# A change to a kernel

A Trainium2 kernel in raw Bass. Each change is traced through the code before it is run; then its result is given, and at the end why.

## The inputs

From the reference program:

~~~python
kernel_name = 'mk_sandwich_d2_jaxref_r8_d471f6'
~~~

The reference program's inputs, by name, type and shape:

~~~text
L0_attn_x: float32 [2, 1024, 128]
L0_attn_Wq: float32 [128, 128]
L0_attn_Wk: float32 [128, 128]
L0_attn_Wv: float32 [128, 128]
L0_attn_Wproj: float32 [128, 128]
L0_attn_bproj: float32 [128]
L0_attn_Wpre: float32 [128, 128]
L0_attn_bpre: float32 [128]
L0_attn_pi: float32 [1]
L0_ffn_router_weight: float32 [8, 128]
L0_ffn_ff_pre_act_weight: float32 [8, 512, 128]
L0_ffn_gate_weight: float32 [8, 512, 128]
L0_ffn_ff_post_act_weight: float32 [8, 128, 512]
L1_attn_Wq: float32 [128, 128]
L1_attn_Wk: float32 [32, 128]
L1_attn_Wv: float32 [32, 128]
L1_attn_Wo: float32 [128, 128]
L1_attn_E: float32 [255, 8]
L1_ffn_fc1_A: float32 [32, 128, 64]
L1_ffn_fc1_B: float32 [32, 64, 512]
L1_ffn_fc2_A: float32 [32, 512, 64]
L1_ffn_fc2_B: float32 [32, 64, 128]
L1_ffn_fc1_logits: float32 [32]
L1_ffn_fc2_logits: float32 [32]
~~~

## The kernel

This version passes the check below. Parts that the changes do not touch are left out, as marked.

~~~python
from contextlib import ExitStack, contextmanager
import concourse.bass as bass
from concourse import mybir
from concourse.alu_op_type import AluOpType as ALU
P = 128
B, N, C = 2, 1024, 128
TOK = B * N
NT = TOK // P
QT_N = N // P
H, DH = 16, 8
SPLIT = 3
KR = SPLIT * SPLIT * DH
# ... lines 13 to 15 left out
CH = 512
# ... lines 17 to 24 left out
REL = 3 * P
# ... lines 26 to 36 left out
class Chain:
    def __init__(self, eng, sem):
        self.eng, self.sem, self.n = eng, sem, 0
    def __call__(self, ins):
        self.n += 1
        ins.then_inc(self.sem, 1)
        self.eng.wait_ge(self.sem, self.n)
class Phase:
    def __init__(self, nc, tag):
        self.nc, self.tag, self.ctx, self.sems = nc, tag, ExitStack(), []
    def sb(self, name, shape, dt=F32):
        return self.ctx.enter_context(self.nc.sbuf_tensor(f"{self.tag}_{name}", shape, dt))
    def pb(self, name, shape, dt=F32):
        return self.ctx.enter_context(self.nc.psum_tensor(f"{self.tag}_{name}", shape, dt))
    def sem(self, name):
        s = self.nc.alloc_semaphore(f"{self.tag}_{name}")
        self.sems.append(s)
        return s
@contextmanager
def phase(nc, tag):
    ph = Phase(nc, tag)
# ... lines 58 to 63 left out
def layer_norm(nc, tag, src, dst=None, add_to=None):
    with phase(nc, tag) as ph:
# ... lines 66 to 68 left out
        s_var, s_std, s_own = ph.sem("var"), ph.sem("std"), ph.sem("own")
# ... lines 70 to 92 left out
def query_rows(eng, QT, qd, j, hs):
    src = qd.rearrange("i (d h) n -> (i d) (h n)", d=DH)[:, hs.start * N:hs.stop * N]
    return eng.dma_start(QT[j * SPLIT * DH:(j + 1) * SPLIT * DH, hs, :].rearrange("p h n -> p (h n)"), src)
def key_rows(eng, KT, kd, j, i, vs, nv):
    src = kd[j, 0:nv * DH, :].rearrange("(d v) n -> d (v n)", d=DH)[:, vs.start * N:vs.stop * N]
    r = (j * SPLIT + i) * DH
    return eng.dma_start(KT[r:r + DH, vs, :].rearrange("p v n -> p (v n)"), src)
def project(nc, tag, b, xn, wq, wk, wv, QT, KT, V, idf, qd, kd, s_near, s_rest, scale, far=None, pre=None, logits=None,
# ... lines 101 to 105 left out
    HN = N // 2
    with phase(nc, tag) as ph:
        xT = ph.sb("xT", [P, N])
        qp, kp = parts or (ph.sb("qp", [P, SPLIT, N], BF16), ph.sb("kp", [P, SPLIT, N], BF16))
        qparts, kparts = [qp[:, i, :] for i in range(SPLIT)], [kp[:, i, :] for i in range(SPLIT)]
        rq, rk = ph.sb("rq", [P, 2, HN]), ph.sb("rk", [P, 2, HN])
        psT = ph.pb("psT", [P, 2, HN])
# ... lines 113 to 115 left out
        (s_t, s_xT, s_q, s_k, s_v, s_pm, s_pre, s_l, s_even, s_odd, s_one) = (
            ph.sem(n) for n in "t xT q k v pm pre l even odd one".split())
        s_qhi, s_qr, s_qmid, s_qlo, s_khi, s_kr, s_kmid, s_klo = (ph.sem(n) for n in "qhi qr qmid qlo khi kr kmid klo".split())
        s_qd, s_kd = (s_parts, s_parts) if s_parts else (ph.sem("qd"), ph.sem("kd"))
        half = lambda c: slice(c * HN, (c + 1) * HN)
        with nc.Block() as block:
            @block.tensor
            def _(pe):
                for n in range(QT_N):
                    last = nc.tensor.transpose(psT[:, n // 4, (n % 4) * P:(n % 4 + 1) * P], xn[:, b * QT_N + n, :], idf[:])
# ... lines 126 to 131 left out
                if pre:
                    for c in range(2):
                        nc.tensor.matmul(psT[:, c, :], pre[0][:], xT[:, half(c)], start=True, stop=True).then_inc(s_pm, 1)
# ... lines 135 to 138 left out
                if pre:
                    negpi, L = logits
                    pe.wait_ge(s_pre, 2)
                    for t in range(QT_N):
                        for c in range(2):
                            if t:
                                pe.wait_ge(s_odd if c else s_even, t)
                            nc.tensor.matmul(psT[:, c, :], pre[2][:, t * P:(t + 1) * P], pre[2][:, half(c)], start=True, stop=True).then_inc(s_l, 1)
            @block.scalar
            def _(act):
                a = nc.scalar.activation
                for c in range(2):
                    act.wait_ge(s_t, c + 1)
                    a(xT[:, half(c)], psT[:, c, :], ACT.Copy).then_inc(s_xT, 1)
                for c in range(2):
                    act.wait_ge(s_q, c + 1)
                    a(qparts[0][:, half(c)], psQ[:, c, :], ACT.Copy, scale=scale).then_inc(s_qhi, 1)
                    act.wait_ge(s_k, c + 1)
                    if far is None:
                        a(kparts[0][0:kr, half(c)], psK[0:kr, c, :], ACT.Copy).then_inc(s_khi, 1)
# ... lines 159 to 161 left out
                    a(qparts[1][:, half(c)], rq[:, c, :], ACT.Copy).then_inc(s_qmid, 1)
                    act.wait_ge(s_kr, c + 1)
                    a(kparts[1][0:kr, half(c)], rk[0:kr, c, :], ACT.Copy).then_inc(s_kmid, 1)
                if pre:
                    for c in range(2):
                        act.wait_ge(s_pm, c + 1)
                        a(pre[2][:, half(c)], psT[:, c, :], ACT.Silu, bias=pre[1][:, 0:1]).then_inc(s_pre, 1)
                    negpi, L = logits
                    for t in range(QT_N):
                        act.wait_ge(s_l, 2 * t + 1)
                        a(L[:, t, 0:HN], psT[:, 0, :], ACT.Copy, scale=negpi[:, 0:1]).then_inc(s_even, 1)
            @block.vector
            def _(dve):
# ... lines 175 to 192 left out
                if pre:
                    negpi, L = logits
                    for t in range(QT_N):
                        dve.wait_ge(s_l, 2 * t + 2)
                        v.tensor_scalar(L[:, t, HN:N], psT[:, 1, :], negpi[:, 0:1], None, ALU.mult).then_inc(s_odd, 1)
# ... lines 198 to 202 left out
            def _(sp):
                def q_rows(i, hs, done):
                    query_rows(sp, QT, qd, i, hs).then_inc(done, 16)
                def k_rows(j, vs, done):
                    for i in range(SPLIT):
                        key_rows(sp, KT, kd, j, i, vs, nv).then_inc(done, 16)
                if earlier:
                    for j in range(SPLIT):
                        query_rows(sp, earlier[0], earlier[2], j, near[1]).then_inc(s_rest, 16)
                        for i in range(SPLIT):
# ... lines 213 to 218 left out
                if s_near:
                    sp.wait_ge(s_qd, 16 * SPLIT)
                    for i in range(SPLIT):
                        q_rows(i, near[0], s_near)
                    sp.wait_ge(s_kd, 16 * SPLIT)
                    for i in range(SPLIT):
                        k_rows(i, knear[0], s_near)
                if far is None:
                    for i in range(SPLIT):
                        q_rows(i, near[1], s_rest)
                        k_rows(i, knear[1], s_rest)
def attend_quads(nc, tag, b, QT, KT, V, L, attn, con, s_near, s_rest):
    QUADS, J, GRP = H // 4, 4, 4
    NTILE = QT_N * J
    W = DH + 1
    idf, fold = con["idf"], con["fold4"]
    with phase(nc, tag) as ph:
# ... lines 236 to 240 left out
        Os = ph.sb("Os", [P, GRP * P])
        rz = ph.sb("rz", [P, GRP, J])
        psS = ph.pb("psS", [P, 2, N])
        psT = ph.pb("psT", [P, 2, N // 2])
        psO = ph.pb("psO", [P, GRP * P])
        psF = ph.pb("psF", [P, GRP, P])
        (s_s, s_z, s_sub, s_t, s_exp, s_pv, s_vh, s_os, s_f, s_rz, s_div, s_clear) = (
            ph.sem(n) for n in "s z sub t exp pv vh os f rz div clear".split())
        with nc.Block() as block:
            @block.tensor
            def _(pe):
                def scores(hq, i, v):
# ... lines 253 to 258 left out
                    last.then_inc(s_s, 1)
                def values(hq, qt, first):
                    g = hq * QT_N + qt
                    pe.wait_ge(s_exp, (g + 1) * J * 2)
                    if qt == 0:
                        pe.wait_ge(s_vh, hq + 1)
                    if qt == GRP or (qt == 0 and not first):
                        pe.wait_ge(s_os, hq * 2 + qt // GRP)
                    for kt in range(QT_N):
                        for j in range(J):
                            last = nc.tensor.matmul(psO[32 * j:32 * j + 32, (qt % GRP) * P:(qt % GRP + 1) * P], Vh[:, kt, j, :],
                                                    Pt[:, qt % 2, j, kt * P:(kt + 1) * P], start=kt == 0, stop=kt == QT_N - 1)
                    last.then_inc(s_pv, 1)
                def to_rows(hq, o, first=False):
                    pe.wait_ge(s_os, hq * 2 + (o + 1))
                    if not first:
                        pe.wait_ge(s_div, hq * 2 + o)
                    for t in range(GRP):
                        last = nc.tensor.matmul(psF[:, t, 0:J * W], Os[:, t * P:(t + 1) * P], fold[:], start=True, stop=True)
                    last.then_inc(s_f, 1)
                def quad(hq, first=False, final=False):
                    for i in range(NTILE):
                        u = hq * NTILE + i
                        qt, j = i // J, i % J
                        pe.wait_ge(s_sub, u + 1)
                        for half in range(2):
                            if not (first and i == 0):
                                pe.wait_ge(s_exp, u * 2 + (half - 1))
                            for k in range(4):
                                kt = half * 4 + k
                                last = nc.tensor.transpose(psT[:, half, k * P:(k + 1) * P], Z[:, j, kt * P:(kt + 1) * P], idf[:])
# ... lines 290 to 292 left out
                        elif not final:
                            if first and i + 3 == NTILE:
                                pe.wait_ge(s_rest, 16 * (SPLIT + SPLIT * SPLIT))
# ... lines 296 to 304 left out
                pe.wait_ge(s_near, 16 * (SPLIT + SPLIT * SPLIT))
# ... lines 306 to 314 left out
            def _(dve):
                def divide(hq, o):
                    dve.wait_ge(s_f, hq * 2 + (o + 1))
                    rows = psF[:, :, 0:J * W].rearrange("p t (j d) -> p t j d", d=W)
                    nc.vector.reciprocal(rz[:], rows[:, :, :, DH]).then_inc(s_rz, 1)
                    dve.wait_ge(s_rz, hq * 2 + (o + 1))
                    out = attn[:, b * QT_N + o * GRP:b * QT_N + (o + 1) * GRP, bass.ts(hq, J * DH)]
                    nc.vector.tensor_tensor(out.rearrange("p t (j d) -> p t j d", d=DH), rows[:, :, :, 0:DH],
                                            spread(rz[:].unsqueeze(3), [P, GRP, J, DH]), ALU.mult).then_inc(s_div, 1)
                def quad(hq, first=False):
                    for i in range(NTILE):
                        u = hq * NTILE + i
                        qt, j = i // J, i % J
                        dve.wait_ge(s_s, u + 1)
# ... lines 329 to 331 left out
                        if qt == 5 and j == 3:
                            divide(hq, 0)
                        if qt == 1 and j == 3 and not first:
                            divide(hq - 1, 1)
                quad(0, first=True)
                with dve.Fori(1, QUADS) as hq:
                    quad(hq)
                divide(QUADS - 1, 1)
            @block.gpsimd
            def _(pool):
                nc.gpsimd.memset(Vh[:], 0.0).then_inc(s_clear, 1)
                pool.wait_ge(s_clear, 1)
                def quad(hq, first=False):
                    for i in range(NTILE):
                        j = i % J
                        pool.wait_ge(s_z, hq * NTILE + (i + 1))
                        nc.gpsimd.tensor_tensor(touch[:, 2, j:j + 1], m[:, j:j + 1], m[:, j:j + 1], ALU.add)
                        nc.gpsimd.tensor_scalar(Z[:, j, :], Z[:, j, :], -1.0, m[:, j:j + 1], ALU.mult, ALU.add).then_inc(s_sub, 1)
                        if i == 4:
                            if not first:
                                pool.wait_ge(s_pv, hq * QT_N)
                                nc.gpsimd.tensor_tensor(touch[:, 1, 0:1], Vh[:, 0, 0, 31:32], Vh[:, 0, 0, 31:32], ALU.add)
                            nc.gpsimd.tensor_copy(Vh[:, :, :, 0:W], V[:, :, bass.ds(hq * J, J), :]).then_inc(s_vh, 1)
                quad(0, first=True)
                with pool.Fori(1, QUADS) as hq:
                    quad(hq)
            @block.scalar
            def _(act):
                def copy_out(hq, o, first=False):
                    act.wait_ge(s_pv, hq * QT_N + (o + 1) * GRP)
                    if not first:
                        act.wait_ge(s_f, hq * 2 + o)
                    nc.scalar.activation(Os[:], psO[:], ACT.Copy).then_inc(s_os, 1)
                def quad(hq, first=False):
                    for i in range(NTILE):
                        u = hq * NTILE + i
                        qt, j = i // J, i % J
                        if qt == 5 and j == 0:
                            copy_out(hq, 0, first)
                        if qt == 1 and j == 0 and not first:
                            copy_out(hq - 1, 1)
                        if j == 0 and not (first and qt < 2):
                            act.wait_ge(s_pv, hq * QT_N + (qt - 1))
                        for half in range(2):
                            act.wait_ge(s_t, u * 2 + (half + 1))
                            nc.scalar.activation(Pt[:, qt % 2, j, half * (N // 2):(half + 1) * (N // 2)], psT[:, half, :], ACT.Exp).then_inc(s_exp, 1)
                quad(0, first=True)
                with act.Fori(1, QUADS) as hq:
                    quad(hq)
                copy_out(QUADS - 1, 1)
def attend_direct(nc, tag, QT, KT, V, attn, con, EBT, scratch, qd, kd, s_near, s_rest, s_parts):
    PB, J, GRP = (H // 4) * QT_N, 4, 4
    GROUPS = B * PB
    NQ, NK = SPLIT * H // J, SPLIT * SPLIT
    TILES = GROUPS * J
    W, BW, KM = DH + 1, 3 * P, KR + SPLIT
    ZR, AR, PR, RR = 3, 8, 6, 3
    idf, idb, fold = con["idf"], con["idb"], con["fold4"]
    lo = lambda qt: max(qt - 1, 0) * P
    hi = lambda qt: min(qt + 2, QT_N) * P
    band = lambda qt: [kt for kt in range(QT_N) if lo(qt) <= kt * P < hi(qt)]
    off = lambda qt: [kt for kt in range(QT_N) if kt not in band(qt)]
    order = lambda qt: band(qt) + off(qt)
    unit_item = lambda G, i: G * 13 + i + i // 2 + (1 if i >= 4 else 0)
    rel_item = lambda G, j: G * 13 + (2, 5, 9, 12)[j]
    extra_item = lambda G: G * 13 + 6
    def pieces(qt):
        found, at = [], 0
        for var, k0, k1 in ((1, lo(qt), N), (0, 0, lo(qt))):
            while k0 < k1:
                width = min(k1 - k0, 512 - at % 512)
                found.append((var, k0, width, at))
                k0, at = k0 + width, at + width
        return found
    with phase(nc, tag) as ph:
        rows = ph.sb("rows", [P, 4, REL])
        A = ph.sb("A", [P, AR, BW])
        Zb = ph.sb("Zb", [P, ZR, J, BW])
        mm = ph.sb("mm", [P, AR, 2])
        m = ph.sb("m", [P, ZR, J])
        neg = ph.sb("neg", [P, ZR, J])
        left = ph.sb("left", [P, J])
        mp = ph.sb("mp", [P, ZR, SPLIT, J], BF16)
        mr = ph.sb("mr", [P, 2, P], BF16)
        Pt = ph.sb("Pt", [P, PR, J * P])
# ... lines 417 to 427 stand in the diff
        s_one, s_load = ph.sem("one"), ph.sem("load")
        with nc.Block() as block:
            @block.tensor
            def _(pe):
                held = {}
                def take(n, user):
                    kind, count = held.get(n % RR, ("", 0))
                    held[n % RR] = user
                    if kind == "unit":
                        pe.wait_ge(s_exp, count)
                    if kind == "rel":
                        pe.wait_ge(s_rows, count)
                    if kind == "extra":
                        G = count
# ... lines 442 to 448 stand in the diff
                    if u == 0:
                        pe.wait_ge(s_near, 16 * (SPLIT + SPLIT * SPLIT))
                    if G == QT_N and j == 0:
                        pe.wait_ge(s_rest, 16 * (SPLIT + SPLIT * SPLIT))
                    if G == PB and j == 0:
                        pe.wait_ge(s_load, 16 * (NQ + NK))
                    out = take(rel_item(G - 3, j), ("rel", u + 1))
                    nc.tensor.matmul(out[:, 0:REL], QT[0:KR, b, hq * J + j, qt * P:(qt + 1) * P], EBT[0:KR, 0:REL], start=True, stop=True).then_inc(s_rel, 1)
                def scores(G, j, part):
                    u, b, hq, qt = G * J + j, G // PB, G % PB // QT_N, G % QT_N
                    if part == 0 and u >= 2:
                        pe.wait_ge(s_h, u - 1)
                    var, k0, width, at = pieces(qt)[part]
                    ins = nc.tensor.matmul(psS[:, u % 2, at:at + width], QT[0:KR, b, hq * J + j, qt * P:(qt + 1) * P],
                                           KT[0:KR, b, hq * 2 + var, k0:k0 + width], start=True, stop=True)
                    if part == len(pieces(qt)) - 1:
                        ins.then_inc(s_s, 1)
                def unit(G, i, ahead):
                    b, hq, qt = G // PB, G % PB // QT_N, G % QT_N
                    kt = order(qt)[i]
                    out = take(unit_item(G, i), ("unit", G * 8 + i + 1))
                    if kt in band(qt):
                        if i == 0:
                            pe.wait_ge(s_sub, (G + 1) * J)
                        for j in range(J):
                            last = nc.tensor.transpose(out[:, j * P:(j + 1) * P], Zb[:, G % ZR, j, kt * P - lo(qt):(kt + 1) * P - lo(qt)], idf[:])
                            if j == J - 1:
                                last.then_inc(s_u, 1)
                            if j < len(ahead):
                                scores(G + 2, i // 2, ahead[j])
                        return
                    if kt == off(qt)[0]:
                        pe.wait_ge(s_md[G % 2], 48 * (G // 2 + 1))
                    var = 0 if kt * P < lo(qt) else 1
                    nc.tensor.matmul(out, KT[0:KM, b, hq * 2 + var, kt * P:(kt + 1) * P],
                                     QT[0:KM, b, hq * J:(hq + 1) * J, qt * P:(qt + 1) * P], start=True, stop=True).then_inc(s_u, 1)
                    for part in ahead:
                        scores(G + 2, i // 2, part)
                def values(G, i):
                    b, hq, qt = G // PB, G % PB // QT_N, G % QT_N
                    q = G * 8 + i
                    if q == 0:
                        pe.wait_ge(s_vh, B * GKV)
                    if i == 0 and G and G % GRP == 0:
                        pe.wait_ge(s_os, G // GRP)
                    pe.wait_ge(s_exp, q + 1)
                    for j in range(J):
                        last = nc.tensor.matmul(psO[32 * j:32 * j + 32, (qt % GRP) * P:(qt % GRP + 1) * P], Vh[:, b, order(qt)[i], hq, :],
                                                Pt[:, q % PR, j * P:(j + 1) * P], start=i == 0, stop=i == QT_N - 1)
                    last.then_inc(s_pv, 1)
                def turn_max(G, out):
                    pe.wait_ge(s_mp, G + 1)
                    nc.tensor.transpose(out[0:SPLIT * J, 0:P // 2].bitcast(BF16), mp[:, G % ZR].rearrange("p s j -> p (s j)"), idb[:]).then_inc(s_mt, 1)
                def to_rows(c, out):
                    pe.wait_ge(s_os, c + 1)
                    for t in range(GRP):
                        last = nc.tensor.matmul(out[:, 256 + t * 64:256 + t * 64 + J * W], Os[:, t * P:(t + 1) * P], fold[:], start=True, stop=True)
                    last.then_inc(s_f, 1)
                for G in range(-3, GROUPS):
                    for i in range(QT_N):
                        ahead = []
                        if 0 <= G + 2 < GROUPS:
                            n = len(pieces((G + 2) % QT_N))
                            ahead = list(range((n + 1) // 2)) if i % 2 == 0 else list(range((n + 1) // 2, n))
                        if G >= 0:
                            unit(G, i, ahead)
                        else:
                            for part in ahead:
                                scores(G + 2, i // 2, part)
                        if i % 2:
                            if G + 3 < GROUPS:
                                relative(G + 3, i // 2)
                            if i == 1 and G >= 1:
                                values(G - 1, 6)
                                values(G - 1, 7)
                            if i > 1 and G >= 0:
                                values(G, i - 3)
                                values(G, i - 2)
                        if i == 3 and G >= -1:
                            out = take(extra_item(G), ("extra", G))
                            if G % 4 == 1 and G > 4:
                                to_rows(G // 4 - 1, out)
                            if G + 1 < GROUPS:
                                turn_max(G + 1, out)
                values(GROUPS - 1, 6)
                values(GROUPS - 1, 7)
                to_rows(GROUPS // GRP - 1, take(extra_item(GROUPS), ("extra", GROUPS)))
            @block.vector
            def _(dve):
                v = nc.vector
                def tile(G, j):
                    u, qt = G * J + j, G % QT_N
                    width = hi(qt) - lo(qt)
                    dve.wait_ge(s_bias[u % AR], 16 * (u // AR + 1))
                    if G >= ZR and j == 0:
                        dve.wait_ge(s_u, (G - ZR) * 8 + len(band((G - ZR) % QT_N)))
                    dve.wait_ge(s_s, u + 1)
                    v.reduce_max(mm[:, u % AR, 1:2], psS[:, u % 2, width:N], AX)
                    v.tensor_tensor_reduce(out=Zb[:, G % ZR, j, 0:width], in0=psS[:, u % 2, 0:width], in1=A[:, u % AR, 0:width], scale=1.0,
                                           scalar=-3e38, op0=ALU.add, op1=ALU.max, accum_out=mm[:, u % AR, 0:1]).then_inc(s_h, 1)
                def group_max(G):
                    dve.wait_ge(s_h, (G + 1) * J)
                    if G >= ZR:
# ... lines 552 to 570 stand in the diff
                    out = attn[:, b * QT_N + o * GRP:b * QT_N + (o + 1) * GRP, hq * J * DH:(hq + 1) * J * DH]
                    v.tensor_tensor(out.rearrange("p t (j d) -> p t j d", d=DH), got[:, :, :, 0:DH],
                                    spread(rz[:].unsqueeze(3), [P, GRP, J, DH]), ALU.mult).then_inc(s_div, 1)
                for G in range(-2, GROUPS):
                    for j in range(J):
                        if G + 2 < GROUPS:
                            tile(G + 2, j)
                            if j == J - 1:
# ... lines 579 to 591 stand in the diff
                own = Chain(pool, s_small)
                g.memset(Vh[:], 0.0).then_inc(s_clear, 1)
                pool.wait_ge(s_clear, 1)
                for b in range(B):
                    for k in range(GKV):
                        g.tensor_copy(Vh[:, b, :, k, 0:W], V[:, b, :, k, :]).then_inc(s_vh, 1)
                for G in range(GROUPS):
                    qt, z = G % QT_N, G % ZR
                    pool.wait_ge(s_m, G + 1)
                    if G >= ZR:
                        pool.wait_ge(s_mt, G - ZR + 1)
                    own(g.tensor_scalar(neg[:, z, :], m[:, z, :], -1.0, None, ALU.mult))
                    own(g.tensor_copy(mp[:, z, 0, :], neg[:, z, :]))
                    own(g.tensor_tensor(left[:], neg[:, z, :], mp[:, z, 0, :], ALU.subtract))
                    own(g.tensor_copy(mp[:, z, 1, :], left[:]))
                    own(g.tensor_tensor(left[:], left[:], mp[:, z, 1, :], ALU.subtract))
                    g.tensor_copy(mp[:, z, 2, :], left[:]).then_inc(s_mp, 1)
                    pool.wait_ge(s_mp, G + 1)
                    for j in range(J):
                        zb = Zb[:, z, j, 0:hi(qt) - lo(qt)]
                        g.tensor_scalar(zb, zb, 1.0, neg[:, z, j:j + 1], ALU.mult, ALU.add).then_inc(s_sub, 1)
            @block.scalar
            def _(act):
                def gather(G, j):
                    u = G * J + j
                    act.wait_ge(s_rel, u + 1)
# ... lines 618 to 623 stand in the diff
                            q = G * 8 + i
                            act.wait_ge(s_u, q + 1)
                            if q >= PR:
                                act.wait_ge(s_pv, q - PR + 1)
# ... lines 628 to 633 stand in the diff
                             spread(con["ones"][0:SPLIT, :].unsqueeze(1), [SPLIT, B * 2 * GKV * QT_N, P])).then_inc(s_one, 16)
                sp.wait_ge(s_one, 16)
                def store(u):
                    sp.wait_ge(s_rows, u + 1)
                    if u >= QT_N:
                        sp.wait_ge(s_bias[u % AR], 16 * (u // AR))
                    sp.dma_start(scratch[u % QT_N][:, 0:REL], rows[:, u % 4, :]).then_inc(s_wr[u % 4], 16)
                def fetch(u):
                    qt = (u // J) % QT_N
                    sp.wait_ge(s_wr[u % 4], 16 * (u // 4 + 1))
                    if u >= AR:
                        sp.wait_ge(s_h, u - AR + 1)
                    src = scratch[u % QT_N]
                    skew = bass.AP(src.tensor, src.offset + 255 - P * (qt - lo(qt) // P), [[BAND - 1, P], [1, hi(qt) - lo(qt)]])
                    sp.dma_start(A[:, u % AR, 0:hi(qt) - lo(qt)], skew).then_inc(s_bias[u % AR], 16)
                def max_rows(G):
                    b, hq, qt = G // PB, G % PB // QT_N, G % QT_N
                    sp.wait_ge(s_me, G + 1)
                    for s in range(SPLIT):
                        sp.dma_start(QT[KR + s:KR + s + 1, b, hq * J:(hq + 1) * J, qt * P:(qt + 1) * P], mr[s * J:(s + 1) * J, G % 2, :]).then_inc(s_md[G % 2], 16)
                for G in range(-3, GROUPS):
                    for j in range(J):
                        u = (G + 3) * J + j
                        if j == 2 and 0 <= G + 1 < GROUPS:
                            max_rows(G + 1)
                        if j == 3 and 4 <= G < 4 + NQ:
                            n = G - 4
                            if n == 0:
                                sp.wait_ge(s_parts, 16 * 2 * SPLIT)
                            query_rows(sp, QT[:, 1], qd[1], n // 4, slice(n % 4 * J, (n % 4 + 1) * J)).then_inc(s_load, 16)
                        if j == 3 and 4 + NQ <= G < 4 + NQ + NK:
                            n = G - 4 - NQ
                            key_rows(sp, KT[:, 1], kd[1], n // SPLIT, n % SPLIT, slice(0, 2 * GKV), 2 * GKV).then_inc(s_load, 16)
                        if u < TILES:
                            store(u)
                        if 1 <= u < TILES + 1:
                            fetch(u - 1)
                for i in range(AR):
                    sp.wait_ge(s_bias[i], 16 * (TILES // AR))
                for i in range(2):
                    sp.wait_ge(s_md[i], 48 * (GROUPS // 2))
def output_projection(nc, tag, attn, w, y, idf, residual=None, bias=None):
    with phase(nc, tag) as ph:
        aT = ph.sb("aT", [P, 2, CH])
        psT = ph.pb("psT", [P, 2, CH])
        psY = ph.pb("psY", [P, 2, TC, C])
        s_t, s_aT, s_y, s_out, s_own = (ph.sem(n) for n in "t aT y out own".split())
        with nc.Block() as block:
            @block.tensor
            def _(pe):
                for g in range(NCH + 1):
                    if g < NCH:
                        for t in range(TC):
                            last = nc.tensor.transpose(psT[:, g % 2, t * P:(t + 1) * P], attn[:, g * TC + t, :], idf[:])
                        last.then_inc(s_t, 1)
                    if g:
                        pe.wait_ge(s_aT, g)
                        if g >= 3:
                            pe.wait_ge(s_out, g - 2)
                        for t in range(TC):
                            last = nc.tensor.matmul(psY[:, (g - 1) % 2, t, :], aT[:, (g - 1) % 2, t * P:(t + 1) * P], w[:],
                                                    start=True, stop=True)
                        last.then_inc(s_y, 1)
            @block.scalar
            def _(act):
                for g in range(NCH):
                    act.wait_ge(s_t, g + 1)
                    if g >= 2:
                        act.wait_ge(s_y, g - 1)
                    nc.scalar.activation(aT[:, g % 2, :], psT[:, g % 2, :], ACT.Copy).then_inc(s_aT, 1)
            @block.vector
            def _(dve):
                own = Chain(dve, s_own)
                if bias is not None:
                    own(nc.vector.tensor_tensor(residual[:], residual[:], spread(bias[:].unsqueeze(1), [P, NT, C]), ALU.add))
                for g in range(NCH):
                    dve.wait_ge(s_y, g + 1)
                    out = y[:, g * TC:(g + 1) * TC, :]
                    if residual is None:
                        nc.vector.tensor_copy(out, psY[:, g % 2]).then_inc(s_out, 1)
                    else:
                        nc.vector.tensor_tensor(out, psY[:, g % 2], residual[:, g * TC:(g + 1) * TC, :], ALU.add).then_inc(s_out, 1)
def to_columns(nc, tag, xn, hT, idf, router=None, logits=None):
    with phase(nc, tag) as ph:
        psT = ph.pb("psT", [P, 2, CH])
        psL = ph.pb("psL", [P, NT, E])
        s_t, s_h, s_l, s_done = (ph.sem(n) for n in "t h l done".split())
        with nc.Block() as block:
            @block.tensor
            def _(pe):
                for g in range(NCH):
                    if g >= 2:
                        pe.wait_ge(s_h, g - 1)
                    for t in range(TC):
                        last = nc.tensor.transpose(psT[:, g % 2, t * P:(t + 1) * P], xn[:, g * TC + t, :], idf[:])
                    last.then_inc(s_t, 1)
                if router is not None:
                    pe.wait_ge(s_h, NCH)
# ... lines 732 to 735 left out
            def _(act):
                for g in range(NCH):
                    act.wait_ge(s_t, g + 1)
                    nc.scalar.activation(hT[:, g * CH:(g + 1) * CH], psT[:, g % 2, :], ACT.Copy).then_inc(s_h, 1)
# ... lines 740 to 744 left out
def sparse_experts(nc, tag, logits, xr, y, con, wp, wg, wo, W1, W2, primitives, logit_rows, logit_all, xin, ydr, s_init):
    full = [P, NT, E]
    flat = "p t e -> p (t e)"
    with phase(nc, tag) as ph:
        p, w, sel, key = (ph.sb(n, full) for n in "p w sel key".split())
# ... lines 750 to 753 left out
        ok, thr, cnt, hot, lo, unit, step, tmp = (ph.sb(n, [P, 1]) for n in "ok thr cnt hot lo unit step tmp".split())
# ... lines 755 to 763 left out
        (A1, s_a1), (B1, s_b1), (A2, s_a2), (B2, s_b2) = (
            (ph.sb(n, [P, KT_C, cols]), ph.sem(n)) for n, cols in (("A1", C), ("B1", DFF), ("A2", DFF), ("B2", C)))
# ... lines 766 to 780 left out
        (s_own, s_exp, s_arg, s_wide, s_col, s_ok, s_n, s_thr, s_cmp, s_pre, s_kept, s_place) = (
            ph.sem(n) for n in "own exp arg wide col ok n thr cmp pre kept place".split())
        s_l, s_larg, s_lexp, s_sc, s_mm, s_w12 = (ph.sem(n) for n in "l larg lexp sc mm w12".split())
        s_idx, s_out, s_y = (ph.sem(n) for n in "idx out yl".split())
        s_w = [ph.sem("w0"), ph.sem("w1")]
        s_xe = [ph.sem(f"xe{i}") for i in range(3)]
        s_t, s_h, s_pg, s_sg, s_ye, s_o, s_oe, s_add = (ph.sem(n) for n in "t h pg sg ye o oe add".split())
        rev, jfac, onehot0, blk, sub, ones, sel16 = (con[n] for n in "rev jfac j blk below ones sel16".split())
# ... lines 789 to 794 left out
        with nc.Block() as block:
            @block.sync
            def _(sp):
# ... lines 798 to 802 left out
                def rows(e):
# ... lines 804 to 806 left out
                for dst, sem, src in ((A1, s_a1, primitives[0]), (B2, s_b2, primitives[3]), (B1, s_b1, primitives[1]), (A2, s_a2, primitives[2])):
                    sp.dma_start(dst[:], src.rearrange("(k p) n -> p k n", p=P)).then_inc(sem, 16)
# ... lines 809 to 811 left out
                for e in range(3):
                    rows(e)
                for e in range(2, E):
                    sp.wait_ge(s_o, e - 1)
                    weights(e)
                    if e + 1 < E:
                        sp.wait_ge(s_add, SLOTS * 16 * (e - 1))
                        rows(e + 1)
# ... lines 820 to 823 left out
            def _(dve):
# ... lines 825 to 829 left out
                dve.wait_ge(s_exp, 1)
# ... lines 831 to 952 left out
            def _(act):
                act.wait_ge(s_arg, 1)
                nc.scalar.activation(p[:], p[:], ACT.Exp).then_inc(s_exp, 1)
# ... lines 956 to 958 left out
                def turn(e):
# ... lines 960 to 962 left out
                    nc.scalar.activation(he[:, e % 2, :], psA[:, 0:CAP], ACT.Copy).then_inc(s_h, 1)
# ... lines 964 to 974 left out
            def _(pe):
# ... lines 976 to 993 left out
                nc.tensor.matmul(psR[:, 0, :], sub[:], eqb[:].rearrange(flat), start=True, stop=True)
                nc.tensor.matmul(psR[:, 1, :], ones[:], eqb[:].rearrange(flat), start=True, stop=True).then_inc(s_pre, 1)
                pe.wait_ge(s_kept, 1)
                nc.tensor.matmul(psK[:, 0, :], sub[:], keptb[:].rearrange(flat), start=True, stop=True)
# ... lines 998 to 1009 left out
                def turn(e):
                    pe.wait_ge(s_xe[e % 3], 16 * (e // 3 + 1))
                    if e:
                        pe.wait_ge(s_h, e)
# ... lines 1014 to 1028 left out
                for e in range(E):
                    pe.wait_ge(s_h, e + 1)
# ... lines 1031 to 1061 left out
def feed_forward(nc, tag, hT, W1, W2, y):
    with phase(nc, tag) as ph:
# ... lines 1064 to 1066 left out
        s_h, s_g, s_y, s_out = (ph.sem(n) for n in "h g y out".split())
        with nc.Block() as block:
            @block.tensor
            def _(pe):
                for c in range(NCH + 1):
                    if c < NCH:
                        for f in range(FT):
# ... lines 1074 to 1076 left out
                            nc.tensor.matmul(psH[:, f % 2, :], W1[:, f * P:(f + 1) * P], hT[:, c * CH:(c + 1) * CH],
                                             start=True, stop=True).then_inc(s_h, 1)
# ... lines 1079 to 1088 left out
            def _(act):
                for c in range(NCH):
                    if c >= 2:
                        act.wait_ge(s_y, c - 1)
                    for f in range(FT):
                        act.wait_ge(s_h, c * FT + f + 1)
# ... lines 1095 to 1100 left out
def sandwich(nc: bass.Bass, x, wqkv0, wpre, bpre, wproj, bproj, pi, router, moe_pre, moe_gate, moe_post,
             wqkv1, wo1, far, band, a1, b1, a2, b2, logit_rows, logit_all, con_f, out):
    keep = ExitStack()
    sb = lambda name, shape, dt=F32: keep.enter_context(nc.sbuf_tensor(name, shape, dt))
    scratch = nc.dram_tensor("relative_rows", (QT_N, P, BAND), F32, kind="Internal").ap()
    qd = nc.dram_tensor("query_parts", (B, SPLIT, P, N), BF16, kind="Internal").ap()
    kd = nc.dram_tensor("key_parts", (B, SPLIT, P, N), BF16, kind="Internal").ap()
# ... lines 1108 to 1125 left out
    with phase(nc, "load") as ph:
        s_x, s_c, s_id, s_fold = ph.sem("x"), ph.sem("c"), ph.sem("id"), ph.sem("fold")
# ... lines 1128 to 1175 left out
    with phase(nc, "a0") as ph:
# ... lines 1177 to 1179 left out
        s_in, s_pi = ph.sem("in"), ph.sem("pi")
# ... lines 1181 to 1195 left out
        for b in range(B):
            with phase(nc, f"a0b{b}") as pb_:
# ... lines 1198 to 1201 left out
                s_near, s_rest = pb_.sem("near"), pb_.sem("rest")
# ... lines 1203 to 1206 left out
    with phase(nc, "e") as ph:
# ... lines 1208 to 1210 left out
        s_ids = ph.sem("ids")
# ... lines 1212 to 1221 left out
    with phase(nc, "a1") as ph:
# ... lines 1223 to 1226 left out
        ebp = ph.sb("ebp", [P, SPLIT, BAND // P, DH], BF16)
        ebx = ph.sb("ebx", [P, BAND // P, SPLIT, SPLIT, DH], BF16)
        EBT = ph.sb("EBT", [P, BAND], BF16)
        with phase(nc, "band") as pw:
            psB = pw.pb("psB", [P, BAND // P, P], BF16)
            s_in, s_own, s_x, s_t = (pw.sem(n) for n in "in own x t".split())
            with nc.Block() as block:
# ... lines 1234 to 1243 left out
                def _(dve):
# ... lines 1245 to 1249 left out
                    for i in range(SPLIT):
                        own(nc.vector.tensor_copy(ebp[:, i], eb[:]))
                        if i < SPLIT - 1:
                            own(nc.vector.tensor_tensor(eb[:], eb[:], ebp[:, i], ALU.subtract))
                    for j in range(SPLIT):
                        last = nc.vector.tensor_copy(ebx[:, :, j], spread(ebp[:, j].unsqueeze(2), [P, BAND // P, SPLIT, DH]))
# ... lines 1256 to 1265 left out
        with phase(nc, "a1b") as pb_:
            QT, KT = pb_.sb("QT", [P, B, H, N], BF16), pb_.sb("KT", [P, B, 2 * GKV, N], BF16)
            V = pb_.sb("V", [P, B, QT_N, GKV, DH + 1])
            qp, kp = pb_.sb("qp", [P, SPLIT, N], BF16), pb_.sb("kp", [P, SPLIT, N], BF16)
            s_near, s_rest, s_parts = pb_.sem("near"), pb_.sem("rest"), pb_.sem("parts")
# ... lines 1271 to 1283 left out
    with phase(nc, "store") as ph:
        s_out = ph.sem("out")
# ... lines 1286 to 1291 left out
def kernel(**inputs):
# ... lines 1293 to 1297 left out
    rel = a["L1_attn_E"]
    last = rel.shape[0] - 1
    band = rel[np.clip(255 - np.arange(BAND), -(last // 2), last // 2) + last // 2]
    groups = a["L1_attn_Wk"].shape[0] // heads
    far = np.concatenate([np.tile(rel[last], groups), np.tile(rel[0], groups)])
# ... lines 1303 to 1342 left out
~~~

## The check

Each version is built for the chip and then run in the instruction-level simulator with its race detector on. The run must end, and the outputs must be finite and agree with the reference within bounds. A version can fail by a data race, a semaphore race, a deadlock, NaN or inf, wrong values, a read of memory that it has not written, or a refusal by the build. The simulator fills memory that was never written with NaN and refuses most reads of bytes that still belong to an earlier tile. The race detector takes semaphore waits and drains, with what follows from them, as order. Queue order serves between TensorE's matmuls and transposes, except in the row-tile case below; on another engine it does not order a compute instruction's write after an earlier compute instruction's read, whatever the distance. It also counts as data races, when nothing orders them, two engines on one PSUM bank and 32-partition quadrant, reads included; two matmuls from different row tiles of one tiling mode into one bank and quadrant; and two Pool instructions in which different Q7 cores both read or both write the same 16 partitions, the cores being counted from each operand's start partition. A wait on an engine's compute instruction covers its earlier compute instructions. Most reads of SBUF or PSUM bytes last written under another tensor's name are refused, padding included.

## Change 1, to the kernel above

~~~diff
--- before.py
+++ after.py
@@ -417,11 +417,12 @@
         Vh = ph.sb("Vh", [P, B, QT_N, GKV, 32])
         Os = ph.sb("Os", [P, GRP * P])
         rz = ph.sb("rz", [P, GRP, J])
+        sums = ph.sb("sums", [P, GRP, J * W])
         psS = ph.pb("psS", [P, 2, N])
         psT = ph.pb("psT", [P, RR, J * P])
         psO = ph.pb("psO", [P, GRP * P])
-        (s_rel, s_rows, s_s, s_h, s_m, s_sub, s_mp, s_mt, s_me, s_u, s_exp, s_pv, s_os, s_f, s_rz, s_div, s_clear, s_vh, s_small) = (
-            ph.sem(n) for n in "rel rows s h m sub mp mt me u exp pv os f rz div clear vh small".split())
+        (s_rel, s_rows, s_s, s_h, s_m, s_sub, s_mp, s_mt, s_me, s_u, s_exp, s_pv, s_os, s_f, s_rz, s_div, s_clear, s_vh, s_small, s_sums) = (
+            ph.sem(n) for n in "rel rows s h m sub mp mt me u exp pv os f rz div clear vh small sums".split())
         s_wr = [ph.sem(f"wr{i}") for i in range(4)]
         s_bias = [ph.sem(f"bias{i}") for i in range(AR)]
         s_md = [ph.sem("md0"), ph.sem("md1")]
@@ -442,7 +443,7 @@
                         if G + 1 < GROUPS:
                             pe.wait_ge(s_me, G + 2)
                         if G % 4 == 1 and G > 4:
-                            pe.wait_ge(s_div, G // 4)
+                            pe.wait_ge(s_sums, G // 4)
                     return psT[:, n % RR, :]
                 def relative(G, j):
                     u, b, hq, qt = G * J + j, G // PB, G % PB // QT_N, G % QT_N
@@ -552,19 +553,14 @@
                         dve.wait_ge(s_mp, G - ZR + 1)
                     u = G * J % AR
                     v.reduce_max(m[:, G % ZR, :], mm[:, u:u + J, :], AX).then_inc(s_m, 1)
-                def max_rows(G):
-                    dve.wait_ge(s_mt, G + 1)
-                    if G >= 2:
-                        dve.wait_ge(s_md[G % 2], 48 * (G // 2))
-                    v.tensor_copy(mr[0:SPLIT * J, G % 2, :], psT[0:SPLIT * J, extra_item(G - 1) % RR, 0:P // 2].bitcast(BF16)).then_inc(s_me, 1)
                 def copy_out(c):
                     dve.wait_ge(s_pv, (c + 1) * GRP * 8)
                     if c:
                         dve.wait_ge(s_f, c)
                     v.tensor_copy(Os[:], psO[:]).then_inc(s_os, 1)
-                def divide(c, n):
-                    dve.wait_ge(s_f, c + 1)
-                    got = psT[:, n % RR, 256:512].rearrange("p (t k) -> p t k", t=GRP)[:, :, 0:J * W].rearrange("p t (j d) -> p t j d", d=W)
+                def divide(c):
+                    dve.wait_ge(s_sums, c + 1)
+                    got = sums[:].rearrange("p t (j d) -> p t j d", d=W)
                     v.reciprocal(rz[:], got[:, :, :, DH]).then_inc(s_rz, 1)
                     dve.wait_ge(s_rz, c + 1)
                     b, hq, o = c // 8, c % 8 // 2, c % 2
@@ -579,13 +575,10 @@
                                 group_max(G + 2)
                         if j == 0 and G > 0 and G % GRP == 0:
                             copy_out(G // GRP - 1)
-                        if j == 1:
-                            if G >= -1 and G + 1 < GROUPS:
-                                max_rows(G + 1)
-                            if G % 4 == 1 and G > 4:
-                                divide(G // 4 - 1, extra_item(G))
+                        if j == 1 and G % 4 == 1 and G > 4:
+                            divide(G // 4 - 1)
                 copy_out(GROUPS // GRP - 1)
-                divide(GROUPS // GRP - 1, extra_item(GROUPS))
+                divide(GROUPS // GRP - 1)
             @block.gpsimd
             def _(pool):
                 g = nc.gpsimd
@@ -618,6 +611,17 @@
                     if u >= 4:
                         act.wait_ge(s_wr[u % 4], 16 * (u // 4))
                     nc.scalar.activation(rows[:, u % 4, :], psT[:, rel_item(G - 3, j) % RR, 0:REL], ACT.Copy).then_inc(s_rows, 1)
+                def max_rows(G):
+                    act.wait_ge(s_mt, G + 1)
+                    if G >= 2:
+                        act.wait_ge(s_md[G % 2], 48 * (G // 2))
+                    nc.scalar.activation(mr[0:SPLIT * J, G % 2, :], psT[0:SPLIT * J, extra_item(G - 1) % RR, 0:P // 2].bitcast(BF16), ACT.Copy).then_inc(s_me, 1)
+                def take_sums(c, n):
+                    act.wait_ge(s_f, c + 1)
+                    if c:
+                        act.wait_ge(s_div, c)
+                    got = psT[:, n % RR, 256:512].rearrange("p (t k) -> p t k", t=GRP)[:, :, 0:J * W]
+                    nc.scalar.activation(sums[:], got, ACT.Copy).then_inc(s_sums, 1)
                 for G in range(-3, GROUPS):
                     for i in range(QT_N):
                         if G >= 0:
@@ -628,6 +632,11 @@
                             nc.scalar.activation(Pt[:, q % PR, :], psT[:, unit_item(G, i) % RR, :], ACT.Exp).then_inc(s_exp, 1)
                         if i % 2 and G + 3 < GROUPS:
                             gather(G + 3, i // 2)
+                        if i == 3 and G % 4 == 1 and G > 4:
+                            take_sums(G // 4 - 1, extra_item(G))
+                        if i == 3 and G >= -1 and G + 1 < GROUPS:
+                            max_rows(G + 1)
+                take_sums(GROUPS // GRP - 1, extra_item(GROUPS))
             @block.sync
             def _(sp):
                 sp.dma_start(KT[KR:KM].rearrange("p b a n -> p (b a n)").rearrange("p (r n) -> p r n", n=P),
~~~

### Trace

1. The hunks in order.
 - Hunk 1: adds SBUF `sums` [P, GRP, J*W] = [128, 4, 36] fp32, 576 bytes a partition, and semaphore `s_sums`.
 - Hunk 2: in `take`, the "extra" case waits on `s_sums` instead of `s_div`, count `G // 4`.
 - Hunk 3: removes the DVE `max_rows`; `divide` loses argument `n` and reads `sums` after `s_sums`, instead of the psT bank after `s_f`.
 - Hunk 4: DVE loop drops the `max_rows(G + 1)` call; `divide(G // 4 - 1)` stays at j == 1.
 - Hunk 5: ACT gains `max_rows` (psT cols 0:64 to `mr`, `s_me`) and `take_sums` (psT cols 256:512 to `sums`, `s_sums`).
 - Hunk 6: ACT loop calls `take_sums`, then `max_rows`, at i == 3, and `take_sums(15, extra_item(64))` after the loop.

2. Operands. `sums` is written only by `take_sums` over [P, 4, 36], from a view of the same shape. `divide` reads all 36 columns after `s_sums`, so each byte read has been written under that name. ScalarE may read PSUM; `mr` is in SBUF, bf16, partitions 0:12. Reading bf16 from PSUM is legal for ScalarE by the Trainium skill's PSUM page (any dtype at an element-aligned address). The multiplication operands of `divide` are both SBUF, which is legal. The growth is 576 bytes, with no total to form.

3. Counts. GROUPS = 2 * 32 = 64, so 16 chunks. In the loop G = 5, 9, ..., 61 gives c = 0..14, and the tail gives c = 15. `take` after extra G = 5 waits `s_sums >= 1`, met by `take_sums(0)`; after G = 61 it waits 15, met by c = 14. For `s_me`, ACT runs G = -1..62, giving `max_rows(0..63)`, 64 increments. PE waits G+2, and at G = 62 that is 64. The counts agree.

4. Does moving the work to ACT close a cycle? At G = 5, ACT does exp (5,3) and gather (8,1), then waits `s_f >= 1`. PE reaches `to_rows(0)` after unit (5,3), relative (8,1) and values (5,0), (5,1), and needs `s_os >= 1`. DVE gives that in its iteration G = 4, j = 0, once `s_pv >= 32`, and PE issued values (3,7) at G = 4, i = 1. The scores PE issues by i = 3 have u = 28 and 29, needing `s_h >= 28`, that is tiles up to group 6, done in DVE iteration 4. None of these needs ACT beyond this point.
 DVE waits in `divide(0)` after tile (7,1), whose scores PE issued at i = 2 and 3. It waits on ACT, which waits on PE, which does not wait on that `divide`. No cycle.

5. `max_rows(6)` on ACT waits `s_mt >= 7`. PE's `turn_max(6)` waits `s_mp >= 7`; Pool gives it from `s_m >= 7`, which DVE produces in its iteration 4. It also waits `s_md[0] >= 144`, that is SP's `max_rows(0)`, `(2)` and `(4)`, the last of them in SP iteration 3. SP's `max_rows(6)` in iteration 5 waits `s_me >= 7`, and ACT gives it after gather (8,1), whose `s_wr` wait needs only store u = 29 of SP iteration 4. First trip: at G = -1, `max_rows(0)` waits `s_mt >= 1`, and `turn_max(0)` runs at PE's G = -1. No deadlock.

6. Reuse of `sums` and `rz`. `take_sums(c)` waits `s_div >= c`, so the reads of `divide(c-1)` are over before `sums` is overwritten. The reciprocal of `divide(c)` waits `s_sums >= c+1`, which follows `s_div >= c`, so the write of `rz` follows the previous multiply's read. Closed by `act.wait_ge(s_div, c)`.

7. Now the psT bank. `psT` is [P, 3, 512] fp32, 2 KiB per middle index, so each index is one bank. At G = 5 the extra item is 5*13+6 = 71, and 71 % 3 = 2. PE writes there twice:
 `to_rows(G // 4 - 1, out)`, columns 256 and up, with `last.then_inc(s_f, 1)`; then
 `turn_max(G + 1, out)`, columns 0:64, partitions 0:12, with `then_inc(s_mt, 1)`.
 ACT now reads that same bank in `take_sums(0, 71)` after only `act.wait_ge(s_f, c + 1)`. Is `turn_max(6)`'s write ordered against that read?

8. In the removed DVE code `max_rows(G + 1)` ran first and waited `s_mt >= G + 2`. That increment sits on the transpose, after `to_rows` on PE, so both reads, including `divide`'s, came after PE's last write to the bank. In the new ACT loop `take_sums` stands before `max_rows`:
 `if i == 3 and G % 4 == 1 and G > 4: take_sums(...)`, then `if i == 3 and G >= -1 ...: max_rows(G + 1)`.
 At G = 5 the waits ACT has passed at the read are `s_u >= 44`, `s_pv >= 38`, `s_rel`, `s_wr`, `s_f >= 1`; its latest `s_mt` wait is 6, from `max_rows(5)`. The `s_mt` value for `turn_max(6)` is 7. So nothing places that transpose before the read.

9. Could the transpose be ordered after the read instead? `turn_max(6)` waits only `s_mp >= 7`. Pool's step for group 6 depends on `s_m >= 7` and `s_mt >= 4`, neither of which follows `take_sums(0)`. The `s_sums` wait in `take` fires only when item 74 (relative (8,2)) takes the bank, after the transpose. Neither direction is ordered.

10. Do the disjoint columns help? The Trainium skill's PSUM page states that TensorE writing and ScalarE reading one bank and 32-partition quadrant collide even at disjoint columns. The transpose writes partitions 0:12, quadrant 0; `take_sums` reads all 128 partitions, quadrant 0 included. The check counts this as a data race. PE issues the transpose right behind the matmul that raises `s_f`, and `s_mp` is likely already at 7, so the overlap in time is close.

11. The other new accesses. `max_rows` waits `s_mt`, so it follows both PE writes; the next user of the bank waits `s_me` and `s_sums`. The tail `take_sums(15, ...)` has no transpose after `to_rows`. The clash recurs for c = 0..14 only.

12. Weighing: counts, shapes and the wait graph hold. The one fault is the unordered pair `take_sums(0)` against `turn_max(6)` in psT bank index 2, first met at G = 5 and present on every schedule as a missing order. The forecast is a data race by PSUM bank conflict.

Verdict before the run: it fails with a data race (chance of passing: 4 in 100).

### Result

The version failed with a data race.

~~~text
PsumBankConflict: PSUM bank conflict (core 0): Activation READ(t1_psT) and the earlier PE WRITE(t1_psT) both use PSUM bank 6, partitions 0-31, and nothing orders them: the earlier instruction is PE instruction #5682 and engine Activation is only synchronized with PE instructions through #5681.
Prior Instruction I-11471 :  PE Matmult wait:S[t1_mp]>=7 out=[dt.bfloat16@t1_psT_set+2048:[[3072, 12], [1, 128]]] in=[dt.bfloat16@idb_set:[[128, 128], [1, 128]], dt.bfloat16@t1_mp_set:[[36, 128], [1, 12]]] start_tensor_calc=True stop_tensor_calc=True is_transpose=True tile_size=(128, 32) tile_position=(0, 0)  update:S[t1_mt]++1
Current Instruction I-19684 : ACT Activation wait:S[t1_f]>=1 out=[dt.float32@t1_sums_set:[[144, 128], [1, 144]]] in=[dt.float32@t1_psT_set+1280:[[1536, 128], [64, 4], [1, 36]], 0, 1, 0] func=ActivationFunctionType.Copy  update:S[t1_sums]++1
~~~

## Trying a fix

Steps 7 to 10 found this. The message's PE #5682, waiting `t1_mp>=7`, is `turn_max(6)`; the Activation waiting `t1_f>=1` is `take_sums(0, 71)`, and both use PSUM bank 6. The read needs `s_mt >= 7`, which `max_rows(6)` waits for directly after it.

~~~diff
--- before.py
+++ after.py
@@ -633,8 +633,8 @@
                         if i % 2 and G + 3 < GROUPS:
                             gather(G + 3, i // 2)
+                        if i == 3 and G >= -1 and G + 1 < GROUPS:
+                            max_rows(G + 1)
                         if i == 3 and G % 4 == 1 and G > 4:
                             take_sums(G // 4 - 1, extra_item(G))
-                        if i == 3 and G >= -1 and G + 1 < GROUPS:
-                            max_rows(G + 1)
                 take_sums(GROUPS // GRP - 1, extra_item(GROUPS))
             @block.sync
~~~

With `max_rows(G + 1)` first, ACT has waited `s_mt >= G + 2`, so both PE writes precede both reads for c = 0..14. Counts and space stay. The lost DVE wait on `s_mt` is a risk for `mm`, but `s_s` follows `unit(G-2, 0)` and its `s_sub` wait, which orders the reuse. `max_rows` needs nothing from `take_sums`, so no cycle appears. A pass is likely. Chance of passing: 92 in 100.

The patched version passed the check.

The pass confirms that calling `max_rows(G + 1)` before `take_sums` orders the transpose before both ACT reads; the patched version was not run on a chip. The patch cures the fault and keeps the whole change. It gives up only the chance of reading the sums before the transpose has landed. No other printed place needs mending: the tail call has no transpose behind `to_rows`.

## Why change 1 failed

The rule that decides the case comes from the check and the Trainium skill's PSUM page: two engines that access one bank and 32-partition quadrant conflict when nothing orders them, even on disjoint columns. Before the change, DVE called `max_rows` ahead of `divide`, so its `s_mt` wait covered both reads.

On a chip (not run) an overlap would raise `PSUM_COLLISION` and the read would mostly return wrong data, by the PSUM page. The transpose directly follows the matmul that releases ACT, so an overlap is possible.

The trace in hindsight. The cause is the one reached before the run; steps 7 to 10 decided it and hold. The recounts hold too: 15 in-loop chunks, 64 `s_me` increments, items 71 and 74 both in index 2, `s_md[0]` at 144. The patched version, with only the two calls exchanged, passed, which supports the deadlock, count and reuse findings of steps 3 to 6. Step 10's "likely already at 7" for `s_mp` is a timing guess on which the finding does not rest.

To carry over. When PSUM reads move to another engine and two PE writes share one bank, check each read against each write that touches the same 32-partition quadrant, since disjoint columns give no protection. Either the read waits for the write, as in the patch, or the write waits for the read. The order of the calls may carry that wait.
